# Reordering the start of the three-way bf16 split of the Q and K projections on the Scalar and Vector queues

A Trainium2 kernel in raw Bass, reviewed for correctness before it was run.

## The reference

~~~python
import numpy as np
import jax
import jax.numpy as jnp
def _softmax(x, axis=-1):
    return jax.nn.softmax(x, axis=axis)
def _gelu(x):
    return jax.nn.gelu(x, approximate=True)
def _silu(x):
    return jax.nn.silu(x)
def _sigmoid(x):
    return jax.nn.sigmoid(x)
def _layernorm(x, axis=-1, eps=1e-05):
    m = jnp.mean(x, axis=axis, keepdims=True)
    v = jnp.var(x, axis=axis, keepdims=True)
    return (x - m) / jnp.sqrt(v + eps)
def _scatter_add(tgt, idx, src, axis=0):
    return tgt.at[idx].add(src)
def _segment_sum(src, seg, n):
    return jax.ops.segment_sum(src, seg, n)
kernel_name = 'mk_seq_postln_d1_jaxref_r8_20f42c'
def setup_inputs(seed: int=0):
    np.random.seed(seed)
    _w = jnp.asarray
    def _L0_attn_setup():
        import jax, jax.numpy as jnp
        import numpy as np
        import math
        B, T, E = (1, 256, 128)
        H = 16
        D = E // H
        L = 64
        key = jax.random.key(seed)
        ks = jax.random.split(key, 7)
        s = lambda fan: 1.0 / math.sqrt(fan)
        return {'hidden_states': jax.random.normal(ks[0], (B, T, E), dtype=jnp.float32), 'Wq': jax.random.normal(ks[1], (E, E), dtype=jnp.float32) * s(E), 'Wk_down': jax.random.normal(ks[2], (L, E), dtype=jnp.float32) * s(E), 'Wv_down': jax.random.normal(ks[3], (L, E), dtype=jnp.float32) * s(E), 'q_to_latent': jax.random.normal(ks[4], (H, D, L), dtype=jnp.float32) * s(D), 'v_up': jax.random.normal(ks[5], (H, L, D), dtype=jnp.float32) * s(L), 'Wout': jax.random.normal(ks[6], (E, E), dtype=jnp.float32) * s(E)}
    _L0_attn_in = _L0_attn_setup()
    def _L0_ffn_setup():
        import jax, jax.numpy as jnp
        import numpy as np
        FP8_MAX = 448.0
        SCALE = 1.0
        _FP8_DTYPE = getattr(jnp, 'float8_e4m3fn', jnp.float16)
        def quantize_e4m3(t, scale):
            return jnp.clip(t / scale, -FP8_MAX, FP8_MAX).astype(_FP8_DTYPE)
        key = jax.random.key(seed)
        kx, kw = jax.random.split(key)
        B, N, C, F = (8, 512, 128, 128)
        x = jax.random.normal(kx, (B, N, C), dtype=jnp.float32)
        weight = jax.random.normal(kw, (F, C), dtype=jnp.float32) * 0.02
        bias = jnp.zeros((F,), dtype=jnp.float32)
        return {'x': x, 'weight': weight, 'bias': bias}
    _L0_ffn_in = _L0_ffn_setup()
    _d = {'L0_attn_hidden_states': _L0_attn_in['hidden_states'], 'L0_attn_Wq': _L0_attn_in['Wq'], 'L0_attn_Wk_down': _L0_attn_in['Wk_down'], 'L0_attn_Wv_down': _L0_attn_in['Wv_down'], 'L0_attn_q_to_latent': _L0_attn_in['q_to_latent'], 'L0_attn_v_up': _L0_attn_in['v_up'], 'L0_attn_Wout': _L0_attn_in['Wout'], 'L0_ffn_weight': _L0_ffn_in['weight'], 'L0_ffn_bias': _L0_ffn_in['bias']}
    _x0 = _d['L0_attn_hidden_states']
    _d['L0_attn_hidden_states'] = jax.random.normal(jax.random.fold_in(jax.random.key(seed), 1), (1, 2048, 128), dtype=_x0.dtype)
    del _x0
    return _d
def reference(L0_attn_hidden_states, L0_attn_Wq, L0_attn_Wk_down, L0_attn_Wv_down, L0_attn_q_to_latent, L0_attn_v_up, L0_attn_Wout, L0_ffn_weight, L0_ffn_bias):
    def _L0_attn_ref(hidden_states, Wq, Wk_down, Wv_down, q_to_latent, v_up, Wout):
        import jax, jax.numpy as jnp
        import numpy as np
        import math
        B, T, E = (1, 256, 128)
        H = 16
        D = E // H
        L = 64
        b, t, e = hidden_states.shape
        h, d, l = q_to_latent.shape
        Q = (hidden_states @ Wq.T).reshape(b, t, h, d)
        latent_k = hidden_states @ Wk_down.T
        latent_v = hidden_states @ Wv_down.T
        q_lat = jnp.einsum('bthd,hdl->bthl', Q, q_to_latent)
        logits = jnp.einsum('bthl,bsl->bhts', q_lat, latent_k) / math.sqrt(l)
        causal = jnp.tril(jnp.ones((t, t), dtype=bool))
        logits = jnp.where(causal[None, None], logits, jnp.float32(-1e+30))
        attn = jax.nn.softmax(logits, axis=-1)
        ctx_lat = jnp.einsum('bhts,bsl->bhtl', attn, latent_v)
        heads = jnp.einsum('bhtl,hld->bthd', ctx_lat, v_up)
        out = heads.reshape(b, t, h * d) @ Wout.T
        return out
    def _L0_ffn_ref(x, weight, bias):
        import jax, jax.numpy as jnp
        import numpy as np
        FP8_MAX = 448.0
        SCALE = 1.0
        _FP8_DTYPE = getattr(jnp, 'float8_e4m3fn', jnp.float16)
        def quantize_e4m3(t, scale):
            return jnp.clip(t / scale, -FP8_MAX, FP8_MAX).astype(_FP8_DTYPE)
        B, N, C = x.shape
        x2d = x.reshape(B * N, C)
        x_mat = quantize_e4m3(x2d, SCALE).astype(jnp.float16)
        w_mat = quantize_e4m3(weight, SCALE).astype(jnp.float16)
        out2d = (x_mat @ w_mat.T).astype(jnp.float32) * (SCALE * SCALE)
        out2d = out2d + bias
        return out2d.reshape(B, N, -1)
    x = L0_attn_hidden_states
    x = _layernorm(x + _L0_attn_ref(x, L0_attn_Wq, L0_attn_Wk_down, L0_attn_Wv_down, L0_attn_q_to_latent, L0_attn_v_up, L0_attn_Wout), axis=-1)
    x = _layernorm(x + _L0_ffn_ref(x, L0_ffn_weight, L0_ffn_bias), axis=-1)
    return x
_drawn_inputs = setup_inputs
def setup_inputs(seed=0):
    import zlib
    import numpy as np
    out = dict(_drawn_inputs(seed))
    spreads = {'L0_ffn_bias': (0.0, 0.1)}
    factors = {}
    for name, (base, spread) in spreads.items():
        noise = np.random.default_rng([zlib.crc32(name.encode()), seed]).standard_normal(out[name].shape)
        drawn = base * np.exp(spread * noise) if base else spread * noise
        out[name] = jnp.asarray(drawn.astype(out[name].dtype))
    for name, factor in factors.items():
        out[name] = (out[name] * factor).astype(out[name].dtype)
    return out
~~~

## The kernel before

This version passed the check below.

Parts that the change does not touch are left out, as marked.

~~~python
import concourse.bass as bass
from concourse import mybir
from contextlib import ExitStack
def postln_block_kernel(nc, x, xT, wqT, wk_down, wv_down, q2lT, v_upT, woutT, ffn_wT, ffn_bias, out):
    f32, bf16, f16 = mybir.dt.float32, mybir.dt.bfloat16, mybir.dt.float16
    fp8 = mybir.dt.float8e4
    ALU, ACT, AX = mybir.AluOpType, mybir.ActivationFunctionType, mybir.AxisListType
    T, E = x.shape
    L = wk_down.shape[0]
    H = 16
    D = E // H
    BT = 128
    NB = T // BT
    CW = 512
    NC = T // CW
    BC = CW // BT
    PARTS = 3
    ROWS = PARTS * PARTS * D
    PAD = 96
    AUG = 128
    VW = 32
    HW = D + 1
    SCALE = 1.0 / 8.0
    EPS = 1e-5
    assert L == 64 and ROWS == 72
    S_TILES = [(i, c, min(CW, (i + 1) * BT - c * CW)) for i in range(NB) for c in range(i // BC + 1)]
    NS = len(S_TILES)
    DIAGONALS = [u for u, (i, c, w) in enumerate(S_TILES) if c == i // BC]
    GROUPS = [[j] for j in range(2 * BC)] + [[8, 9], [10, 11], [12, 13, 14, 15]]
    NG = len(GROUPS)
# ... lines 31 to 38 left out
    TILES = [tiles_of(js) for js in GROUPS]
    FIRST = [sum(len(t) for t in TILES[:n]) for n in range(NG + 1)]
    NT = FIRST[NG]
    LAST_TILES, LAST_ENDS = [], []
# ... lines 43 to 46 left out
    LAST_NG = len(LAST_TILES)
    LAST_FIRST = [BC * n for n in range(LAST_NG + 1)]
    def layout(last):
        return (LAST_TILES, LAST_FIRST) if last else (TILES, FIRST)
    UNROLL = 3
    S_RING, T_RING, P_RING = 3, 3, 3
    EARLY = 20
    assert NS == NT and H % UNROLL == 1 and sorted(sum(GROUPS, [])) == list(range(NB))
    with ExitStack() as ctx:
        def sb(name, shape, dt=f32):
            return ctx.enter_context(nc.sbuf_tensor(name, shape, dt))
        def sem(name):
            return ctx.enter_context(nc.semaphore(name))
# ... lines 60 to 68 left out
        bias_sb = sb("bias_sb", [BT, E])
        wkh_sb = sb("wkh_sb", [E, E])
        wvh_sb = sb("wvh_sb", [E, E])
        rest = sb("rest", [E, 2, CW])
        q_parts = sb("q_parts", [E, PARTS, T], bf16)
        k_parts = sb("k_parts", [E, PARTS, T], bf16)
# ... lines 75 to 109 left out
        s_bank = [ctx.enter_context(nc.psum_tensor(f"s_bank{n}", [BT, CW], f32)) for n in range(S_RING)]
        t_bank = [ctx.enter_context(nc.psum_tensor(f"t_bank{n}", [BT, CW], f32)) for n in range(T_RING)]
        o_bank = ctx.enter_context(nc.psum_tensor("o_bank", [BT, CW], f32))
        misc = ctx.enter_context(nc.psum_tensor("misc", [BT, CW], f32))
        turned = misc[:, 0:NB * UNROLL * HW].rearrange("p (b r) -> p b r", r=UNROLL * HW)
        max_t = misc[0:PARTS * NB, CW - BT // 2:].bitcast(bf16)
        q_dram = nc.dram_tensor("q_parts_dram", [E, PARTS, T], bf16, kind="Internal").ap()
        k_dram = nc.dram_tensor("k_parts_dram", [E, PARTS, T], bf16, kind="Internal").ap()
# ... lines 118 to 123 left out
        preset = sem("preset")
        k_folded = sem("k_folded")
        v_folded = sem("v_folded")
        k_folded_sb = sem("k_folded_sb")
        v_folded_sb = sem("v_folded_sb")
        projected = sem("projected")
        first_part = sem("first_part")
        rest_ready = sem("rest_ready")
        second_part = sem("second_part")
        third_part = sem("third_part")
        values_copied = sem("values_copied")
        q_stored = [sem(f"q_stored{c}") for c in range(NC)]
# ... lines 136 to 156 left out
        HEAD_SEMS = [cleared, qk_loaded, max_loaded, s_ready, s_reduced, max_ready, max_split, max_turned, max_copied,
# ... lines 158 to 191 left out
        CONSTANTS, PRESETS = 11 + UNROLL, 2
        LOOPS = (H - 2) // UNROLL
        QK_LOADS, MAX_LOADS = 16 * (PARTS + 1), 16
        SPLIT_AFTER, TURN_MAX_AFTER = 7, 9
        block = ctx.enter_context(nc.Block())
        banks = t_bank + [o_bank]
        chunk_bank = s_bank + [o_bank]
        LAST = (H - 1) % UNROLL
        WEIGHT_STEPS = 9
        @block.sync
        def _(sp):
# ... lines 203 to 213 left out
            def store_parts(n):
                c, is_k = n // 2, n % 2
                cs = slice(c * CW, (c + 1) * CW)
                dst, src, done = (k_dram, k_parts, k_stored) if is_k else (q_dram, q_parts, q_stored)
                sp.wait_ge(third_part, n + 1)
                sp.dma_start(dst[:, :, cs], src[:, :, cs]).then_inc(done[c], 16)
            def load_head(h, b, cs, done):
# ... lines 221 to 272 left out
        def _(pool):
# ... lines 274 to 277 left out
            pool.wait_ge(constants, 2)
            pool.tensor_copy(ident_b[:], ident_f[:]).then_inc(constants, 1)
            pool.wait_ge(constants, 3)
            pool.memset(mask[:], 0.0).then_inc(constants, 1)
            pool.wait_ge(constants, 4)
            pool.affine_select(out=mask[:, CW - BT:], in_=mask[:, CW - BT:], compare_op=ALU.is_ge, fill=-1e30,
                               base=0, pattern=[[-1, BT]], channel_multiplier=1).then_inc(constants, 1)
            pool.wait_ge(constants, 5)
            pool.memset(k_aug[PAD:128, 0, :], 1.0).then_inc(constants, 1)
            pool.wait_ge(constants, 6)
            pool.memset(eps[:], EPS).then_inc(constants, 1)
            pool.wait_ge(constants, 7)
            pool.memset(q_aug[64:128, 1:UNROLL, :].bitcast(f32), 0.0).then_inc(constants, 1)
            pool.wait_ge(constants, 8)
            pool.memset(k_aug[64:96, 1:UNROLL, :].bitcast(f32), 0.0).then_inc(constants, 1)
            pool.wait_ge(constants, 9)
            pool.memset(k_aug[PAD:128, 1:UNROLL, :], 1.0).then_inc(constants, 1)
            pool.wait_ge(constants, 10)
            pool.memset(v_head[:], 0.0).then_inc(constants, 1)
            pool.wait_ge(constants, 11)
            for b in range(UNROLL):
                pool.memset(v_head[:, b, :, b * HW + D:(b + 1) * HW], 1.0).then_inc(constants, 1)
            pool.wait_ge(constants, 11 + UNROLL)
            pool.wait_ge(chunk_loaded[NC - 1], QK_LOADS)
            pool.dma_start(x_sb[:], x.rearrange("(b p) e -> p b e", p=BT)).then_inc(tail_loaded, 16)
            pool.dma_start(wout_sb[:], woutT).then_inc(tail_loaded, 16)
            pool.dma_start(wf_sb[:], ffn_wT).then_inc(tail_loaded, 16)
            pool.dma_start(bias_sb[:], ffn_bias.rearrange("(o e) -> o e", o=1).broadcast_to([BT, E])).then_inc(tail_loaded, 16)
            def copy_values(h, b):
                pool.tensor_copy(v_head[:, b, :, b * HW:b * HW + D], v_all[:, :, bass.ds(h * D, D)]).then_inc(v_ready[b], 1)
            def split_max(b, first=False):
                done = max_split[b]
                pool.wait_ge(max_ready[b], 1)
                if not first:
                    pool.wait_ge(max_turned[(b + 2) % UNROLL], 1)
                pool.tensor_copy(max_parts[:, 0, :], neg_max[:]).then_inc(done, 1)
                pool.wait_ge(done, 1)
                pool.tensor_tensor(max_rest[:], neg_max[:], max_parts[:, 0, :], ALU.subtract).then_inc(done, 1)
                pool.wait_ge(done, 2)
                pool.tensor_copy(max_parts[:, 1, :], max_rest[:]).then_inc(done, 1)
                pool.wait_ge(done, 3)
                pool.tensor_tensor(max_parts[:, 2, :], max_rest[:], max_parts[:, 1, :], ALU.subtract).then_inc(done, 1)
            def mask_group(b, n, last=False):
                tiles, start = layout(last)
                for k, (j, c, o, col) in enumerate(tiles[n]):
                    if c == j // BC:
                        pool.wait_ge(t_exped[b], start[n] + k + 1)
                        d = probs[:, (b * NG + n) % P_RING, col + o:col + o + BT]
                        pool.affine_select(out=d, in_=d, compare_op=ALU.is_ge, fill=0.0, base=0,
                                           pattern=[[1, BT]], channel_multiplier=-1).then_inc(masked[b], 1)
            pool.wait_ge(values_copied, NC)
            copy_values(0, 0)
            split_max(0, first=True)
            mask_group(0, 0)
            mask_group(0, 1)
            def step(h, b, last_next=False):
                nxt, old = (b + 1) % UNROLL, (b + 2) % UNROLL
                pool.wait_ge(p_used[old], NG)
                copy_values(h + 1, nxt)
                for n in range(2, NG):
                    mask_group(b, n)
                    if n == SPLIT_AFTER:
                        split_max(nxt)
                mask_group(nxt, 0, last_next)
                mask_group(nxt, 1, last_next)
            with pool.Fori(0, LOOPS) as it:
                for k in range(UNROLL):
                    step(it * UNROLL + k, k)
            for h in range(LOOPS * UNROLL, H - 1):
                step(h, h % UNROLL, h + 2 == H)
            steps = [0]
            def root_step(ins):
                ins.then_inc(root_steps, 1)
                steps[0] += 1
                pool.wait_ge(root_steps, steps[0])
            def invert_deviation(c):
                cs = slice(c * BC, (c + 1) * BC)
                v, a, g = root[:, 0, :], root[:, 1, :], rstd[:, 0, cs]
                pool.wait_ge(z_moments, c + 1)
                root_step(pool.tensor_scalar(v, mv[:, 0, cs, 1], EPS, None, ALU.add))
                root_step(pool.tensor_scalar(g.bitcast(mybir.dt.int32), v.bitcast(mybir.dt.int32), -0.5,
                                             float(0x5F3759DF), ALU.mult, ALU.add))
                for k in range(3):
                    root_step(pool.tensor_tensor(a, g, g, ALU.mult))
                    root_step(pool.tensor_tensor(a, a, v, ALU.mult))
                    root_step(pool.tensor_scalar(a, a, -0.5, 1.5, ALU.mult, ALU.add))
                    ins = pool.tensor_tensor(g, g, a, ALU.mult)
                    if k < 2:
                        root_step(ins)
                ins.then_inc(z_inverted, 1)
            for n in range(2, LAST_NG):
                mask_group(LAST, n, True)
                if n == LAST_ENDS[2] - 1:
                    invert_deviation(0)
            for c in range(NC):
                pool.wait_ge(y_ready, c + 1)
                pool.wait_ge(y_rounded, c + 1)
                for t in range(c * BC, (c + 1) * BC):
                    ins = pool.tensor_tensor(y[:, t, :], y[:, t, :], bias_sb[:], ALU.add)
                ins.then_inc(y_biased, 1)
        @block.scalar
        def _(act):
            def part(n, p):
                c = n // 2
                return (k_parts if n % 2 else q_parts)[:, p, c * CW:(c + 1) * CW]
            for n in range(2 * NC + 1):
                if n < 2 * NC:
                    act.wait_ge(projected, n + 1)
                    act.activation(part(n, 0), banks[n % 4][:], ACT.Copy).then_inc(first_part, 1)
                if n == 0:
                    act.wait_ge(k_folded, 1)
                    act.activation(wkh_sb[:], misc[:, 0:E], ACT.Copy, scale=SCALE).then_inc(k_folded_sb, 1)
                if n >= 1:
                    act.wait_ge(rest_ready, n)
                    act.activation(part(n - 1, 1), rest[:, (n - 1) % 2, :], ACT.Copy).then_inc(second_part, 1)
            act.wait_ge(v_folded, 1)
            act.activation(wvh_sb[:], misc[:, E:2 * E], ACT.Copy).then_inc(v_folded_sb, 1)
            for c in range(NC):
                act.wait_ge(projected, 2 * NC + c + 1)
                act.activation(v_all[:, c * BC:(c + 1) * BC, :].rearrange("p b e -> p (b e)"),
                               banks[c][:], ACT.Copy).then_inc(values_copied, 1)
            def exp_group(b, n, first=False, last=False):
                if n >= P_RING:
                    act.wait_ge(p_used[b], n - P_RING + 1)
                elif not first:
                    act.wait_ge(p_used[(b + 2) % UNROLL], NG + n - P_RING + 1)
                tiles, start = layout(last)
                for k, (j, c, o, col) in enumerate(tiles[n]):
                    u = start[n] + k
                    act.wait_ge(t_ready[b], u + 1)
                    act.activation(probs[:, (b * NG + n) % P_RING, col + o:col + CW],
                                   t_bank[(b * NT + u) % T_RING][:, o:CW], ACT.Exp).then_inc(t_exped[b], 1)
            def copy_max(b, first=False):
                if not first:
                    act.wait_ge(max_loaded[(b + 2) % UNROLL], MAX_LOADS)
                act.wait_ge(max_turned[b], 1)
                act.activation(max_rows[:], max_t, ACT.Copy).then_inc(max_copied[b], 1)
            def copy_sums(b):
                act.wait_ge(p_used[b], NG)
                act.activation(ctx_sb[:], o_bank[:], ACT.Copy).then_inc(o_copied[b], 1)
            copy_max(0, first=True)
            exp_group(0, 0, first=True)
            exp_group(0, 1, first=True)
            def step(b, last_next=False):
                nxt = (b + 1) % UNROLL
                for n in range(2, NG):
                    exp_group(b, n)
                    if n == TURN_MAX_AFTER:
                        copy_max(nxt)
                exp_group(nxt, 0, last=last_next)
                if b == UNROLL - 1:
                    copy_sums(b)
                exp_group(nxt, 1, last=last_next)
            with act.Fori(0, LOOPS) as it:
                for k in range(UNROLL):
                    step(k)
            for h in range(LOOPS * UNROLL, H - 1):
                step(h % UNROLL, h + 2 == H)
            for n in range(1, LAST_NG):
                if n >= 2:
                    exp_group(LAST, n, last=True)
                if n in LAST_ENDS:
                    c = LAST_ENDS.index(n)
                    act.wait_ge(p_used[LAST], n)
                    act.activation(ctx_sb[:, c * BT:(c + 1) * BT], chunk_bank[c][:, 0:BT],
                                   ACT.Copy).then_inc(sums_copied, 1)
            def deviation(c, which, moments, done):
                cs = slice(c * BC, (c + 1) * BC)
                act.wait_ge(moments, c + 1)
                act.activation(dev[:, which, cs], mv[:, which, cs, 1], ACT.Sqrt, bias=eps[:]).then_inc(done, 1)
            def copy_heads(c):
                act.wait_ge(heads_turned, c + 1)
                act.activation(heads_t[:, c, :], chunk_bank[c][:], ACT.Copy).then_inc(heads_copied, 1)
            def copy_y(c):
                act.wait_ge(y_turned, c + 1)
                act.activation(y_t[:, c, :], chunk_bank[c][:, 0:CW // 2].bitcast(bf16), ACT.Copy).then_inc(y_copied, 1)
            def round_ffn(c):
                act.wait_ge(ffn_ready, c + 1)
                act.activation(f_h[:, c * BC:(c + 1) * BC, :].rearrange("p b e -> p (b e)"), chunk_bank[c][:],
                               ACT.Copy).then_inc(ffn_rounded, 1)
            def norm(c, which, src, dst, inverted, shifted, steps, done):
                act.wait_ge(inverted, c + 1)
                act.wait_ge(shifted, steps)
                for t in range(c * BC, (c + 1) * BC):
                    ins = act.activation(dst[:, t, :], src[:, t, :], ACT.Identity, bias=shift[:, which, t:t + 1],
                                         scale=rstd[:, which, t:t + 1])
                ins.then_inc(done, 1)
            def first_norm(c):
                norm(c, 0, z, y, z_inverted, z_shift, c, y_ready)
            def second_norm(c):
                norm(c, 1, y, z, r_inverted, r_shift, c + 1, out_ready)
            def widen_y(c):
                act.wait_ge(y_rounded, c + 1)
                act.activation(y_b[:, c * BC:(c + 1) * BC, :], y8[:, c * BC:(c + 1) * BC, :],
                               ACT.Copy).then_inc(yb_ready, 1)
            deviation(1, 0, z_moments, z_dev)
            copy_y(0)
            first_norm(1)
            copy_heads(3)
            round_ffn(0)
            deviation(2, 0, z_moments, z_dev)
            widen_y(1)
            copy_y(1)
            first_norm(2)
            round_ffn(1)
            deviation(0, 1, r_moments, r_dev)
            widen_y(2)
            copy_y(2)
            deviation(3, 0, z_moments, z_dev)
            round_ffn(2)
            first_norm(3)
            deviation(1, 1, r_moments, r_dev)
            widen_y(3)
            copy_y(3)
            second_norm(0)
            round_ffn(3)
            deviation(2, 1, r_moments, r_dev)
            second_norm(1)
            deviation(3, 1, r_moments, r_dev)
            second_norm(2)
        @block.tensor
        def _(pe):
            pe.wait_ge(q_weights_loaded, 16)
            for n in range(2 * NC):
                c, is_k = n // 2, n % 2
                if n == 1:
                    pe.wait_ge(k_weights_loaded, 32)
                    pe.matmul(misc[:, 0:E], wk_sb[:], q2l_sb[:], start=True, stop=True).then_inc(k_folded, 1)
                    pe.wait_ge(k_folded_sb, 1)
                if not is_k:
                    pe.wait_ge(xT_loaded[c], 16)
                if n >= 4:
                    pe.wait_ge(rest_ready, n - 3)
                pe.matmul(banks[n % 4][:], (wkh_sb if is_k else wqT_sb)[:], xT_sb[:, c * CW:(c + 1) * CW],
                          start=True, stop=True).then_inc(projected, 1)
            pe.wait_ge(v_weights_loaded, 32)
            pe.matmul(misc[:, E:2 * E], wv_sb[:], vup_sb[:], start=True, stop=True).then_inc(v_folded, 1)
            def project_values(i):
                c, t = i // BC, i * BT
                if i == 0:
                    pe.wait_ge(v_folded_sb, 1)
                pe.wait_ge(rest_ready, NC + c + 1)
                mm = pe.matmul(banks[c][:, t - c * CW:t - c * CW + BT], xT_sb[:, t:t + BT], wvh_sb[:],
                               start=True, stop=True)
                if i % BC == BC - 1:
                    mm.then_inc(projected, 1)
            def max_tile(b, u, first=False):
                i, c, w = S_TILES[u]
# ... lines 526 to 601 left out
                        if n + 2 == SPLIT_AFTER and more2:
                            pe.wait_ge(cleared[b], 1)
                        if n + 2 == SPLIT_AFTER + 1 and more2:
                            pe.wait_ge(qk_loaded[old], QK_LOADS)
                        score_group(b, n + 2, tiles)
                        if n + 2 == TURN_MAX_AFTER:
                            turn_max(nxt)
                    else:
                        if n + 2 == NG:
                            pe.wait_ge(max_loaded[nxt], MAX_LOADS)
                        score_group(nxt, n + 2 - NG, tiles, last=not more2)
                assert not tiles
                if b == UNROLL - 1:
                    pe.wait_ge(max_copied[nxt], 1)
                    turn_sums(b)
            with pe.Fori(0, LOOPS) as it:
                for k in range(UNROLL):
                    step(k, True)
            for h in range(LOOPS * UNROLL, H - 1):
                step(h % UNROLL, h + 2 < H)
            def last_value_part(n, part):
                if part == 0:
                    pe.wait_ge(t_exped[LAST], LAST_FIRST[n + 1])
                half = len(LAST_TILES[n]) // 2
                for j, c, o, col in LAST_TILES[n][part * half:(part + 1) * half]:
                    if c == j // BC:
                        pe.wait_ge(masked[LAST], j + 1)
                    for q in range(o // BT, BC):
                        p0 = col + q * BT
                        mm = pe.matmul(chunk_bank[c][q * VW:(q + 1) * VW, 0:BT], v_head[:, LAST, j, :],
                                       probs[:, (LAST * NG + n) % P_RING, p0:p0 + BT],
                                       start=j == 0, stop=j == BC * c + q)
                if part == 1:
                    mm.then_inc(p_used[LAST], 1)
            def turn_last_sums(c):
                pe.wait_ge(sums_copied, c + 1)
                pe.matmul(chunk_bank[c][:, 0:BC * HW].rearrange("p (b r) -> p b r", r=HW),
                          ctx_sb[:, c * BT:(c + 1) * BT], sel[:, :, 0:HW], start=True, stop=True).then_inc(sums_turned, 1)
            def turn_heads(c):
                pe.wait_ge(heads_ready, c + 1)
                for b in range(BC):
                    mm = pe.transpose(chunk_bank[c][:, b * BT:(b + 1) * BT], heads[:, c * BC + b, :], ident_f[:])
                mm.then_inc(heads_turned, 1)
            def project_out(c, blocks=range(BC)):
                pe.wait_ge(heads_copied, c + 1)
                for b in blocks:
                    mm = pe.matmul(chunk_bank[c][:, b * BT:(b + 1) * BT], heads_t[:, c, b * BT:(b + 1) * BT],
                                   wout_sb[:], start=True, stop=True)
                if b == BC - 1:
                    mm.then_inc(attn_ready, 1)
            def turn_y(c):
                pe.wait_ge(yb_ready, c + 1)
                for b in range(BC):
                    mm = pe.transpose(chunk_bank[c][:, b * BT // 2:(b + 1) * BT // 2].bitcast(bf16),
                                      y_b[:, c * BC + b, :], ident_b[:])
                mm.then_inc(y_turned, 1)
            def linear(c):
                pe.wait_ge(y_copied, c + 1)
                for b in range(BC):
                    mm = pe.matmul(chunk_bank[c][:, b * BT:(b + 1) * BT], y_t[:, c, b * BT:(b + 1) * BT],
                                   w_q[:], start=True, stop=True)
                mm.then_inc(ffn_ready, 1)
            pe.wait_ge(tail_loaded, 64)
            pe.wait_ge(v_ready[LAST], 1)
            for n in range(LAST_NG):
                if n == LAST_NG - 1:
                    pe.wait_ge(weights_ready, WEIGHT_STEPS)
                    turn_y(0)
                last_value_part(n, 0)
                for k in range(BC):
                    if k == BC // 2:
                        last_value_part(n, 1)
                    if n + 2 < LAST_NG:
                        score_tile(LAST, n + 2, k, last=True)
                    for c, end in enumerate(LAST_ENDS[:-1]):
                        if n == end and k == 1:
                            turn_last_sums(c)
                        if n == end + 1 and k == 1:
                            turn_heads(c)
                        if n == end + 2 and k % 2 and c < 2:
                            project_out(c, range(k - 1, k + 1))
            project_out(2)
            turn_last_sums(3)
            turn_heads(3)
            linear(0)
            project_out(3)
            turn_y(1)
            linear(1)
            turn_y(2)
            linear(2)
            turn_y(3)
            linear(3)
        @block.vector
        def _(dve):
            last = UNROLL - 1
            dve.memset(tile_max[:], -3.0e38).then_inc(p_used[last], NG)
            dve.memset(rstd[:, 0, :], 0.0).then_inc(o_copied[last], 1)
            dve.memset(recip[:], 0.0).then_inc(normalised[last], 1)
            dve.memset(q_aug[64:128, 0, :].bitcast(f32), 0.0).then_inc(preset, 1)
            dve.memset(k_aug[64:96, 0, :].bitcast(f32), 0.0).then_inc(preset, 1)
            dve.wait_ge(constants, 2)
            dve.tensor_copy(sel[:], ident_f[:].rearrange("p (q r) -> p q r", q=BC)[:, :, 0:UNROLL * HW]).then_inc(preset, 1)
            def part(n, p):
                c = n // 2
                return (k_parts if n % 2 else q_parts)[:, p, c * CW:(c + 1) * CW]
            for n in range(2 * NC + 1):
                if n < 2 * NC:
                    dve.wait_ge(first_part, n + 1)
                    if n >= 2:
                        dve.wait_ge(third_part, n - 1)
                    dve.tensor_tensor(rest[:, n % 2, :], banks[n % 4][:], part(n, 0),
                                      ALU.subtract).then_inc(rest_ready, 1)
                if n >= 1:
                    dve.wait_ge(second_part, n)
                    dve.tensor_tensor(part(n - 1, 2), rest[:, (n - 1) % 2, :], part(n - 1, 1),
                                      ALU.subtract).then_inc(third_part, 1)
            def reduce_tile(b, u):
                i, c, w = S_TILES[u]
                dve.wait_ge(s_ready[b], u + 1)
                scores, top = s_bank[(b * NS + u) % S_RING][:, 0:w], tile_max[:, b, i, c:c + 1]
                if c == i // BC:
                    if i >= BC:
                        dve.wait_ge(s_reduced[b], DIAGONALS[i - BC] + 1)
                    ins = dve.tensor_tensor_reduce(masked_scores[:, i % BC, 0:w], scores, mask[:, CW - w:], 1.0, -3.0e38,
                                                   ALU.add, ALU.max, top)
                else:
                    ins = dve.tensor_reduce(top, scores, AX.X, ALU.max)
                ins.then_inc(s_reduced[b], 1)
            def negate_max(b):
                dve.wait_ge(s_reduced[b], NS)
                dve.tensor_reduce(neg_max[:], tile_max[:, b], AX.X, ALU.max, negate=True).then_inc(max_ready[b], 1)
            def normalise(h, b):
                sums = turned.rearrange("p b (k r) -> p b k r", r=HW)
                out_heads = heads[:].rearrange("p b (h d) -> p b h d", d=D)[:, :, bass.ds(h - (UNROLL - 1), UNROLL), :]
                dve.wait_ge(ctx_turned[b], 1)
                dve.reciprocal(recip[:], sums[:, :, :, D]).then_inc(recip_ready, 1)
                dve.wait_ge(recip_ready, 1)
                dve.sem_clear(recip_ready)
                dve.tensor_tensor(out_heads, sums[:, :, :, 0:D],
                                  recip[:].rearrange("p b (k o) -> p b k o", o=1).broadcast_to([BT, NB, UNROLL, D]),
                                  ALU.mult).then_inc(normalised[b], 1)
            dve.wait_ge(constants, 5)
            for u in range(NS):
                reduce_tile(0, u)
            negate_max(0)
            for u in range(EARLY):
                reduce_tile(1, u)
            def step(h, b, more2):
                nxt, old = (b + 1) % UNROLL, (b + 2) % UNROLL
                for u in range(EARLY, NS):
                    reduce_tile(nxt, u)
                negate_max(nxt)
                if more2:
                    for u in range(EARLY):
                        reduce_tile(old, u)
                if b == UNROLL - 1:
                    normalise(h, b)
            with dve.Fori(0, LOOPS) as it:
                for k in range(UNROLL):
                    step(it * UNROLL + k, k, True)
            for h in range(LOOPS * UNROLL, H - 1):
                step(h, h % UNROLL, h + 2 < H)
            count = [0]
            def weight_step(ins):
                ins.then_inc(weights_ready, 1)
                count[0] += 1
                dve.wait_ge(weights_ready, count[0])
            dve.wait_ge(tail_loaded, 64)
            weight_step(dve.tensor_scalar(w_t[:, 0, :], wf_sb[:], 448.0, -448.0, ALU.min, ALU.max))
            weight_step(dve.tensor_scalar(w_t[:, 1, :], wf_sb[:], 240.0, -240.0, ALU.min, ALU.max))
            weight_step(dve.tensor_scalar(w8[:, 0, :], w_t[:, 1, :], 1.0, None, ALU.mult, saturate=False))
            weight_step(dve.tensor_scalar(w8[:, 1, :], w_t[:, 0, :], 0.5, None, ALU.mult, saturate=False))
            weight_step(dve.tensor_tensor(w_t[:, 2, :], w_t[:, 0, :], w_t[:, 0, :], ALU.mult))
            weight_step(dve.tensor_scalar(w_t[:, 2, :], w_t[:, 2, :], 128.0 ** 2, None, ALU.is_ge))
            weight_step(dve.scalar_tensor_tensor(out=w_t[:, 3, :], in0=w8[:, 1, :], scalar=2.0, in1=w8[:, 0, :],
                                                 op0=ALU.mult, op1=ALU.subtract))
            weight_step(dve.tensor_tensor(w_t[:, 1, :], w_t[:, 3, :], w_t[:, 2, :], ALU.mult))
            weight_step(dve.tensor_tensor(w_q[:], w_t[:, 1, :], w8[:, 0, :], ALU.add))
            assert count[0] == WEIGHT_STEPS
            def chunk(tensor, c):
                return tensor[:, c * BC:(c + 1) * BC]
            def flat(tensor, c):
                return chunk(tensor, c).rearrange("p b e -> p (b e)")
            def copy_last_sums(c):
                dve.wait_ge(p_used[LAST], LAST_ENDS[c])
                dve.tensor_copy(ctx_sb[:, c * BT:(c + 1) * BT], chunk_bank[c][:, 0:BT]).then_inc(sums_copied, 1)
            def normalise_last(c):
                sums = chunk_bank[c][:, 0:BC * HW].rearrange("p (b d) -> p b d", d=HW)
                inverse = chunk(recip, c)[:, :, 0:1]
                dve.wait_ge(sums_turned, c + 1)
                dve.reciprocal(inverse, sums[:, :, D:HW]).then_inc(sums_inverted, 1)
                dve.wait_ge(sums_inverted, c + 1)
                dve.tensor_tensor(chunk(heads, c)[:, :, E - D:], sums[:, :, 0:D],
                                  inverse.broadcast_to([BT, BC, D]), ALU.mult).then_inc(heads_ready, 1)
            def copy_heads(c):
                dve.wait_ge(heads_turned, c + 1)
                dve.tensor_copy(heads_t[:, c, :], chunk_bank[c][:]).then_inc(heads_copied, 1)
            def moments(c, which, src, stats_done, done):
                for t in range(c * BC, (c + 1) * BC):
                    dve.bn_stats(stats[:, which, t, :], src[:, t, :]).then_inc(stats_done, 1)
                for t in range(c * BC, (c + 1) * BC):
                    dve.wait_ge(stats_done, t + 1)
                    ins = dve.bn_aggr(mv[:, which, t, :], stats[:, which, t, :])
                ins.then_inc(done, 1)
            def residual(c):
                dve.wait_ge(attn_ready, c + 1)
                dve.tensor_tensor(flat(z, c), chunk_bank[c][:], flat(x_sb, c), ALU.add).then_inc(z_ready, 1)
                dve.wait_ge(z_ready, c + 1)
                moments(c, 0, z, z_stats, z_moments)
            def first_norm(c):
                dve.wait_ge(z_inverted, c + 1)
                dve.wait_ge(z_moments, c + 1)
                for t in range(c * BC, (c + 1) * BC):
                    ins = dve.tensor_scalar(y[:, t, :], z[:, t, :], mv[:, 0, t, 0:1], rstd[:, 0, t:t + 1],
                                            ALU.subtract, ALU.mult)
                ins.then_inc(y_ready, 1)
                round_y(c)
                dve.wait_ge(y_rounded, c + 1)
                dve.tensor_copy(chunk(y_b, c), chunk(y8, c)).then_inc(yb_ready, 1)
            def round_y(c):
                dve.wait_ge(y_ready, c + 1)
# ... lines 823 to 837 left out
            def last_norm(c):
# ... lines 839 to 842 left out
                for t in range(c * BC, (c + 1) * BC):
                    ins = dve.tensor_scalar(z[:, t, :], y[:, t, :], mv[:, 1, t, 0:1], rstd[:, 1, t:t + 1],
                                            ALU.subtract, ALU.mult)
                ins.then_inc(last_out_ready, 1)
            def first_scale(c):
# ... lines 848 to 877 left out
_INS = ["x", "xT", "wqT", "wk_down", "wv_down", "q2lT", "v_upT", "woutT", "ffn_wT", "ffn_bias"]
def kernel(L0_attn_hidden_states, L0_attn_Wq, L0_attn_Wk_down, L0_attn_Wv_down, L0_attn_q_to_latent,
# ... lines 880 to 885 left out
    T, E = x.shape
    H, D, L = L0_attn_q_to_latent.shape
# ... lines 888 to 901 left out
    for name in _INS:
        a = np.ascontiguousarray(laid[name])
        arrays[f"in_{name}"] = a
        args.append(nc.dram_tensor(f"in_{name}", a.shape, _mybir.dt.from_np(a.dtype), kind="ExternalInput").ap())
    out = nc.dram_tensor("out", (T, E), _mybir.dt.from_np(x.dtype), kind="ExternalOutput").ap()
# ... lines 907 to 910 left out
~~~

## The change

The prologue splits each projected 512-column chunk of Q and K into three bf16 parts, with the Scalar engine rounding and the Vector engine subtracting. The change finishes pieces 0 and 1 (the first Q and K chunks) one after the other, instead of starting the next piece before the previous one is complete. Their third parts, and so their stores to DRAM, become ready sooner. From piece 3 on, the software-pipelined order is the same as before, now written with small helper functions.

~~~diff
--- before.py
+++ after.py
@@ -379,18 +379,25 @@
         def _(act):
             def part(n, p):
                 c = n // 2
                 return (k_parts if n % 2 else q_parts)[:, p, c * CW:(c + 1) * CW]
-            for n in range(2 * NC + 1):
-                if n < 2 * NC:
-                    act.wait_ge(projected, n + 1)
-                    act.activation(part(n, 0), banks[n % 4][:], ACT.Copy).then_inc(first_part, 1)
-                if n == 0:
-                    act.wait_ge(k_folded, 1)
-                    act.activation(wkh_sb[:], misc[:, 0:E], ACT.Copy, scale=SCALE).then_inc(k_folded_sb, 1)
-                if n >= 1:
-                    act.wait_ge(rest_ready, n)
-                    act.activation(part(n - 1, 1), rest[:, (n - 1) % 2, :], ACT.Copy).then_inc(second_part, 1)
+            def take_first(n):
+                act.wait_ge(projected, n + 1)
+                act.activation(part(n, 0), banks[n % 4][:], ACT.Copy).then_inc(first_part, 1)
+            def take_second(n):
+                act.wait_ge(rest_ready, n + 1)
+                act.activation(part(n, 1), rest[:, n % 2, :], ACT.Copy).then_inc(second_part, 1)
+            take_first(0)
+            act.wait_ge(k_folded, 1)
+            act.activation(wkh_sb[:], misc[:, 0:E], ACT.Copy, scale=SCALE).then_inc(k_folded_sb, 1)
+            take_second(0)
+            take_first(1)
+            take_second(1)
+            for n in range(2, 2 * NC):
+                take_first(n)
+                if n > 2:
+                    take_second(n - 1)
+            take_second(2 * NC - 1)
             act.wait_ge(v_folded, 1)
             act.activation(wvh_sb[:], misc[:, E:2 * E], ACT.Copy).then_inc(v_folded_sb, 1)
             for c in range(NC):
                 act.wait_ge(projected, 2 * NC + c + 1)
@@ -703,19 +710,24 @@
             dve.tensor_copy(sel[:], ident_f[:].rearrange("p (q r) -> p q r", q=BC)[:, :, 0:UNROLL * HW]).then_inc(preset, 1)
             def part(n, p):
                 c = n // 2
                 return (k_parts if n % 2 else q_parts)[:, p, c * CW:(c + 1) * CW]
-            for n in range(2 * NC + 1):
-                if n < 2 * NC:
-                    dve.wait_ge(first_part, n + 1)
-                    if n >= 2:
-                        dve.wait_ge(third_part, n - 1)
-                    dve.tensor_tensor(rest[:, n % 2, :], banks[n % 4][:], part(n, 0),
-                                      ALU.subtract).then_inc(rest_ready, 1)
-                if n >= 1:
-                    dve.wait_ge(second_part, n)
-                    dve.tensor_tensor(part(n - 1, 2), rest[:, (n - 1) % 2, :], part(n - 1, 1),
-                                      ALU.subtract).then_inc(third_part, 1)
+            def subtract_first(n):
+                dve.wait_ge(first_part, n + 1)
+                if n >= 2:
+                    dve.wait_ge(third_part, n - 1)
+                dve.tensor_tensor(rest[:, n % 2, :], banks[n % 4][:], part(n, 0), ALU.subtract).then_inc(rest_ready, 1)
+            def subtract_second(n):
+                dve.wait_ge(second_part, n + 1)
+                dve.tensor_tensor(part(n, 2), rest[:, n % 2, :], part(n, 1), ALU.subtract).then_inc(third_part, 1)
+            for n in range(2):
+                subtract_first(n)
+                subtract_second(n)
+            for n in range(2, 2 * NC):
+                subtract_first(n)
+                if n > 2:
+                    subtract_second(n - 1)
+            subtract_second(2 * NC - 1)
             def reduce_tile(b, u):
                 i, c, w = S_TILES[u]
                 dve.wait_ge(s_ready[b], u + 1)
                 scores, top = s_bank[(b * NS + u) % S_RING][:, 0:w], tile_max[:, b, i, c:c + 1]
~~~

## The check

The check is the build for the chip, then a run in the instruction-level simulator with its race detector on. The run must end, and the outputs must be finite and agree with the reference within bounds. The ways it can end:

A. it passes
B. a data race: two accesses to the same memory (SBUF, PSUM or DRAM) that nothing orders, a PSUM bank conflict among them
C. a semaphore race: a wait that different increments can meet, or an increment or clear that is not ordered with a wait and can change what the wait sees
D. deadlock or hang: instructions wait on each other for ever, whether the build finds the cycle, the simulator stops, or the run times out
E. NaN or inf turns up in an output or on the way
F. wrong values: finite, but they differ from the reference by more than the check allows
G. a read of memory that was never written or still holds another tile's data, or an access out of bounds
H. the build refuses the kernel: no space, an operand or instruction that the hardware rules do not allow, or a check of the builder such as low-precision accumulation
I. the chip stops the program with an error

## The review, before the run

With T = 2048 and CW = 512, NC = 4, so there are eight pieces, n = 0..7, even for Q and odd for K.

**New orders, written out**
- Scalar: F0, fold copy, S0, F1, S1, F2, F3, S2, F4, S3, F5, S4, F6, S5, F7, S6, S7.
- Vector: A0, B0, A1, B1, A2, A3, B2, A4, B3, A5, B4, A6, B5, A7, B6, B7.
- Here F and S are `take_first` and `take_second`, and A and B are `subtract_first` and `subtract_second`.
- The guard `if n > 2` skips S1 and B1 at n = 2, where they are already done. Each piece appears exactly once on each list.

**Counts**
- `first_part`, `rest_ready`, `second_part` and `third_part` each get eight increments, in piece order, from one engine.
- A wait for n + 1 therefore always means piece n. The old waits `rest_ready, n` for piece n - 1 became `rest_ready, n + 1` for piece n, which is the same threshold.

**Deadlock**
- F0 needs matmul 0. The fold copy needs `k_folded`, which PE issues before `pe.wait_ge(k_folded_sb, 1)`.
- The fold copy still comes before S0 and F1, so PE is released for matmul 1 without needing anything from F1.
- S0 needs A0, and A0 needs F0. B0 needs S0. F1 needs matmul 1. A1 needs F1, S1 needs A1 and B1 needs S1.
- A3 needs F3, which Scalar issues before S2, and B2 then needs S2.
- PE's `rest_ready, n - 3` asks at most for 4, at n = 7; A3 supplies it without needing matmul 7. Every edge points to an earlier item, so there is no cycle.

**`rest`, two slots**
- A2 overwrites slot 0, which S0 and B0 read. `dve.wait_ge(third_part, n - 1)` asks for 1, which is B0, and B0 waited for S0.
- A3 asks for 2, which is B1. A4 asks for 3, which is B2, already issued. A7 asks for 6, which is B5, also issued.
- The fresh read of `rest` in B is ordered through Scalar: A raises `rest_ready`, S waits for it and raises `second_part`, and B waits for that. No Vector read depends on bare program order, which the Trainium skill's VectorE page warns does not suffice.

**Place of least trust: A2's wait**
- It waits for `third_part` ≥ 1 when two increments, B0 and B1, have already been issued.
- Both come from the Vector queue in order, so only B0 can bring the value to 1. The kernel already uses this form in `moments`, where four `stats_done` increments precede waits for t + 1.

**PSUM banks**
- Scalar and Vector both read `banks[n % 4]`, but A waits for `first_part`, so they do not overlap on one bank.
- PE reuses the bank for n + 4 only after `rest_ready` ≥ n + 1, which follows both reads.
- `project_values` waits for `NC + c + 1`, which is A(4 + c), the last reader of `banks[c]`.
- `misc` is read for the fold before PE's second write to it, through `k_folded_sb`. The skill's PSUM rule of guarding by bank and quadrant is kept.

**Stores**
- `store_parts(n)` waits for `third_part` ≥ n + 1. That implies B(n), S(n), A(n) and F(n), so all three parts are written.
- The old order also made B0 follow F1 and B1 follow F2. Losing that extra order affects no shown reader: each store takes only its own chunk, and each chunk's load of the first head waits for that chunk's store semaphores.

**Tail of the prologue**
- Both queues end with the same work and the same final thresholds as before, so later code inherits the same ordering.

**Numerics and build**
- Operands, shapes, dtypes and functions are the same; only the order changed. Helpers take `n` as a parameter, so there is no late-binding error. No new allocation or instruction form appears, and nothing is read before it is written.

Chances: A 94%, B 2%, C 1.5%, D 1%, E 0.2%, F 0.5%, G 0.3%, H 0.3%, I 0.2%.
Forecast: A

## The result

The version passed the check.

## Which parts matter

Each of these was run through the same check:

- the change without its part at lines 383 to 392 (from `for n in range(2 * NC + 1):`) of the kernel before: passed the check
- the change without its part at lines 707 to 717 (from `for n in range(2 * NC + 1):`) of the kernel before: passed the check

## Why

The change reorders two queues and nothing else. It holds because every semaphore threshold still names one piece, and because nothing in either new order waits, directly or through another queue, for something queued behind itself.

**Counts.** With `NC = 4` there are eight pieces. Write F and S for `take_first` and `take_second`, and A and B for `subtract_first` and `subtract_second`.
- Scalar now issues F0, the fold copy, S0, F1, S1, F2, F3, S2, then F and S in turn, ending F7, S6, S7.
- Vector issues A0, B0, A1, B1, A2, A3, B2, then A and B in turn, ending A7, B6, B7.
- `if n > 2:` skips S1 and B1 at n = 2, because both are already done. Without that guard, S1 and B1 would run twice. `second_part` and `third_part` would then run one ahead of the pieces, and `sp.wait_ge(third_part, n + 1)` could release a store before its third part is written (not run).
- If `take_second(1)` were dropped instead, Vector would stop at B1, waiting for `second_part` ≥ 2. The next increment would be S2, which waits for A2, and A2 stands after B1 on the Vector queue. That is a deadlock (not run).

**The fold copy.** On PE, `pe.wait_ge(k_folded_sb, 1)` stands before matmul 1. On Scalar, the fold copy that raises `k_folded_sb` stands before `take_first(1)`, which needs matmul 1. If the fold copy were moved after `take_first(1)`, Scalar would wait for matmul 1 while PE waited for the copy queued behind it (not run).

**The two slots of `rest`.** A(n) overwrites slot n % 2, last read by S(n-2) and B(n-2).
- `dve.wait_ge(third_part, n - 1)` is met only by B(n-2). B(n-2) itself waited for S(n-2) through `second_part`.
- In the new order A2 asks for 1 and A3 for 2, which are B0 and B1. From A4 on, the wait names the B just in front of it on the Vector queue.
- If Vector ran one piece further ahead, so that A4 stood before B2, A4 would wait for an increment queued behind itself (not run).
- `take_second(n)` waits for `rest_ready` at n + 1. If the old `rest_ready, n` had been kept after the argument became the piece itself, S0 would read slot 0 with nothing ordering it after A0 (not run).

**The PSUM banks.** Scalar's read of `banks[n % 4]` precedes Vector's, through `first_part`. PE writes the bank again for piece n + 4 only after `rest_ready` reaches n + 1, which is A(n). `project_values` waits for `NC + c + 1`, which is A(4 + c), the last reader of `banks[c]` among the Q and K pieces.

**The runs with a part left out.** Both passed.
- With the old Scalar loop, S0 follows F1 and S1 follows F2. Vector's B0 and B1 merely wait longer, because F1 and F2 wait for nothing that those B steps supply.
- With the old Vector loop, A1 and B0 swap places, as do A2 and B1. Scalar's S0 and S1 need only A0 and A1, which Vector still reaches.

So the two halves do not depend on each other for correctness. Each new order also passed with the other queue's old order.

**What is not settled.** No timing is shown, so it is not known whether the stores of pieces 0 and 1 become ready sooner. The sync queue's calls of `store_parts` are among the lines left out. The passing run covers them, but they cannot be traced here.

## On a chip

No run on a chip is shown. The hazard most relevant to this change is the stale read between two adjacent Vector instructions with no semaphore between them, which the Trainium skill's page "VectorE: DVE Perf Modes" reports as measured; by the code, B reads what A wrote only through `rest_ready` and `second_part`, so the new adjacency of A(n) and B(n) does not rest on queue order. Whether the new order is faster on a chip rests on nothing shown.

## The review in hindsight

The forecast of A was right. The deciding step was writing both queues out in full and then tracing edges: "S0 needs A0, and A0 needs F0. B0 needs S0. F1 needs matmul 1", together with the note that the fold copy stays ahead of F1. That closed the deadlock question, the main danger when steps on two queues that wait for each other are permuted.

The second useful step was putting numbers on the reuse waits of `rest`: A2 asks for 1, A3 for 2, A4 for 3, "which is B2, already issued". It showed that the two slots suffice and that no A waits for a later B.

The place named as least trusted, A2's wait for 1 after two increments were already issued, was closed soundly. Both increments come from one queue, so only B0 can bring the value to 1.

The review did not ask whether each half would stand alone with the other's old order. The same edge list would have answered it, and the two runs now show that both do. No step of the review is contradicted by the result.

## What to carry to other kernels

When steps on two queues that feed each other are reordered, write out both new orders in full. Check that each step appears once, that each threshold still names the same step, and that nothing waits, directly or through another queue, for a step behind itself. For a buffer with few slots, put a number on every reuse wait and find the instruction that supplies it. Whether one side can be changed alone is a separate question: trace its new order against the other side's old order. Here both mixtures passed.
